# A change to a kernel

A Trainium2 kernel in raw Bass. Each change is traced through the code before it is run; then its result is given, and at the end why.

## The inputs

From the reference program:

~~~python
kernel_name = 'mk_cond_resid_d4_seqx_r4_804f51'
~~~

The reference program's inputs, by name, type and shape:

~~~text
x: float32 [128, 64, 1024]
itok_B_0_15: int32 [128]
itok_B_78_3631: int32 [128]
itok_B_1_7: int32 [128]
itok_B_8_3872: int32 [128]
L0_cond_weights: float32 [16, 64, 64]
L1_cond_log_dt: float32 [64]
L1_cond_C: float32 [64, 64, 2]
L1_cond_log_A_real: float32 [64, 64]
L1_cond_A_imag: float32 [64, 64]
L1_cond_D: float32 [64]
L2_cond_weight: float32 [1024, 1024]
L2_cond_bias: float32 [1024]
L2_cond_lora_a_weights: float32 [8, 16, 1024]
L2_cond_lora_b_weights: float32 [8, 1024, 16]
L2_cond_scaling_factors: float32 [8]
L3_cond_log_dt: float32 [64]
L3_cond_C: float32 [64, 64, 2]
L3_cond_log_A_real: float32 [64, 64]
L3_cond_A_imag: float32 [64, 64]
L3_cond_D: float32 [64]
~~~

## The kernel

This version passes the check below. Parts that the changes do not touch are left out, as marked.

~~~python
import math
from contextlib import ExitStack
import concourse.bass as bass
from concourse import mybir
ALU = mybir.AluOpType
ACT = mybir.ActivationFunctionType
F32 = mybir.dt.float32
F16 = mybir.dt.float16
I32 = mybir.dt.int32
U8 = mybir.dt.uint8
P = 128
B, C, T = 128, 64, 1024
NBLK = T // P
NID, NADAPT, RANK = 16, 8, 16
XS, WS = 32.0, 64.0
FS = XS * WS
PAIRS = B // 2
NXIN = 8
GPAIRS = 4
STEPS = PAIRS // GPAIRS
NXH = 4
NPART = 4
HG = 4
NG = C // HG
TB = 16
CHUNK = TB * TB
NCH = T // CHUNK
TL = TB + 1
CH = 2 * C // NBLK
# ... lines 30 to 32 left out
KROW = P + CHUNK
# ... lines 34 to 40 left out
def at_least(engine, semaphore, value):
    if not (isinstance(value, int) and value <= 0):
        engine.wait_ge(semaphore, value)
def build(nc, x, ids0, len1, ids2, len3, w0, ssm1, ssm3, w2, bias2, lora_a, lora_b, lora_s, out):
    with ExitStack() as ctx:
        def sem(name):
            return ctx.enter_context(nc.semaphore(name))
        def sb(name, shape, dt):
            return ctx.enter_context(nc.sbuf_tensor(name, shape, dt))
        x1_dram = nc.dram_tensor("x1_scratch", [NBLK, P, C, B], F32).ap()
        krow_t = nc.dram_tensor("krow_scratch", [2, C, 2, KROW], F16)
        krow = krow_t.ap()
        tab_dram = nc.dram_tensor("tab_scratch", [2 * NG, P, TAB], F32).ap()
        ps = ctx.enter_context(nc.psum_tensor("ps", [P, 8, 512], F32))
        ident = sb("ident", [P, P], F32)
        w2t = sb("w2t", [P, 2, NBLK, T], F16)
        at = sb("at", [P, 2, NBLK, P], F16)
        bt = sb("bt", [P, 2, T], F16)
        adapter_scale = sb("adapter_scale", [P, B], F32)
# ... lines 60 to 66 stand in the diff
            return v if dt == F32 else v.bitcast(dt)
        x1f = part_of(gbuf, 0, 16).rearrange("p (h k b) -> p h k b", h=HG, k=NBLK)
        prm = part_of(gbuf, 0, 8)
# ... lines 70 to 72 left out
        turn_r = part_of(gbuf, 24.5, 1)
        left_tmp = part_of(gbuf, 25.5, TL / 16)
# ... lines 75 to 82 stand in the diff
        lowf = part_of(gbuf, 32, 2).rearrange("p (h b) -> p h b", h=HG)
        lowh = part_of(gbuf, 34, 1, F16)
        lowl = part_of(gbuf, 35, 1, F16)
        khl = sb("khl", [P, 2 * CHUNK], F16)
# ... lines 87 to 110 stand in the diff
        s3l = area(8, 3, F16).rearrange("p (h k b) -> p h k b", h=HG, k=NCH - 1)
# ... lines 112 to 117 left out
        v32 = area(56, 6).rearrange("p (h n t) -> p h n t", h=HG, n=3)
        past = area(62, 8).rearrange("p (s t) -> p s t", s=2)
        m32 = area(62, 4).rearrange("p (h t) -> p h t", h=HG)
        u32 = area(66, 4).rearrange("p (h t) -> p h t", h=HG)
        uh = area(70, 2, F16)
        ul = area(72, 2, F16)
# ... lines 124 to 128 left out
        outt = area(96, 16).rearrange("p (h t) -> p h t", h=HG)
        x3t = area(112, 8, F16).rearrange("p (q s k t) -> p q s k t", q=2, s=2, k=NBLK)
        vd = (vd1, vd3)
        ut = (ut1, ut3)
        st = ((s1[:, 0], s1[:, 1]), (s3h, s3l))
# ... lines 134 to 139 stand in the diff
        quarter_own = small[:, 3:4]
# ... lines 141 to 145 left out
        len3i = small[:, 8:9].bitcast(I32)
# ... lines 147 to 153 stand in the diff
        consts_loaded = sem("consts_loaded")
        iota_done = sem("iota_done")
        ids_loaded = sem("ids_loaded")
        w0_loaded = sem("w0_loaded")
        ssm_loaded = sem("ssm_loaded")
# ... lines 159 to 161 left out
        params_ready = sem("params_ready")
# ... lines 163 to 168 left out
        tables_ready = sem("tables_ready")
        k_summed = sem("k_summed")
        k_scaled = sem("k_scaled")
        d_added = sem("d_added")
        k_hi = sem("k_hi")
        k_split = sem("k_split")
# ... lines 175 to 196 stand in the diff
        w2_lo = sem("w2_lo")
# ... lines 198 to 203 left out
        g1_turned = sem("g1_turned")
# ... lines 205 to 228 left out
        v_lo = sem("v_lo")
        u_hi = sem("u_hi")
        u_lo = sem("u_lo")
# ... lines 232 to 235 left out
        past_summed = sem("past_summed")
# ... lines 237 to 239 left out
        LOT_B, LOT_A, LOT_W = 0, 1, 2
        x_pairs = x.rearrange("(n q) c t -> (q c) n t", q=2)
        def lot_target(n, part):
            if isinstance(n, int) and n == LOT_B:
                return bt[:, part, :].rearrange("p (m o) -> p m o", m=NBLK)
            if isinstance(n, int) and n == LOT_A:
# ... lines 246 to 255 stand in the diff
            at0 = NLEFT * LEFT + n * HG * TB
            return tab[:, :, at0:at0 + HG * TB].rearrange("p q (r j) -> p q r j", j=TB)
        def four(tile):
            return tile.rearrange("p (q r a) -> p q r a", q=HG, r=HG)
# ... lines 260 to 268 left out
        def _(sp):
            for n, row in enumerate((ids0, len1, ids2)):
                sp.dma_start(ids[:, n, :], row.rearrange("(o b) -> o b", o=1).to_broadcast([P, B])).then_inc(ids_loaded, 16)
            sp.dma_start(len3i, len3.rearrange("(b o) -> b o", o=1)).then_inc(ids_loaded, 16)
            for quarter in range(4):
                cols = slice(quarter * (C * C // 4), (quarter + 1) * (C * C // 4))
                sp.dma_start(w0n[0:NID, cols], w0.rearrange("i c d -> i (c d)")[:, cols]).then_inc(w0_loaded, 16)
# ... lines 276 to 283 stand in the diff
                sp.wait_ge(s0_even_out, (2 * i + k + 1) * (STEPS // 2))
                sp.wait_ge(s0_odd_out, (2 * i + k + 1) * (STEPS // 2))
# ... lines 286 to 295 left out
            stage0(0, True)
# ... lines 297 to 303 stand in the diff
            def load_x1(g, h, half):
                blocks = slice(half * (NBLK // 2), (half + 1) * (NBLK // 2))
                src = x1_dram.rearrange("k p d b -> p d k b")[:, bass.ds(HG * g + h, 1), blocks].rearrange("p o k b -> p (o k) b")
                sp.dma_start(x1f[:, h, blocks], src).then_inc(x1_loaded[h], 16)
            def wait_u(v, g):
                sp.wait_ge(u_lo, made(v, g) + 1)
# ... lines 310 to 373 left out
            for h in range(HG):
                sp.wait_ge(out_stored[h], 16 * NG)
# ... lines 376 to 404 stand in the diff
                return t[:, :, 0:TB].rearrange("p h (a o) -> p h a o", o=1).to_broadcast([P, HG, TB, TB])
# ... lines 406 to 409 left out
            def make_tables(v, g):
# ... lines 411 to 423 left out
                pool.wait_ge(v_parts, 2 * n + 2)
# ... lines 425 to 431 stand in the diff
                at_least(pool, u_lo, n)
                ptt(u4, left_of(v, 3), right_of(v, 1), ALU.mult).then_inc(u_parts, 1)
                pool.wait_ge(u_parts, 2 * n + 2)
                ptt(u4, u4, m4, ALU.add).then_inc(u_made, 1)
            def past_of(g):
                pool.wait_ge(u_lo, made(1, g) + 1)
                for h in range(HG):
# ... lines 439 to 446 stand in the diff
            pool.wait_ge(zeros_ready, 2)
# ... lines 448 to 458 left out
                body(g, True)
# ... lines 460 to 482 stand in the diff
                mm.then_inc(params_turned, 1)
            def sum_k(c):
                pe.wait_ge(tables_ready, c + 1)
                if isinstance(c, int) and c == 0:
# ... lines 487 to 501 stand in the diff
                for m in range(2 * STEPS):
                    n = 2 * STEPS * i + m
# ... lines 504 to 518 stand in the diff
                    if first and k == 0:
                        if step == 0:
                            turn_lot(LOT_B)
# ... lines 522 to 534 stand in the diff
                stage0(i, False)
            sum_k(NBLK - 1)
            pe.wait_ge(s0_even_out, NBLK * STEPS // 2)
            pe.wait_ge(s0_odd_out, NBLK * STEPS // 2)
            x_of = ((x1h, x1l), (x3h, x3l))
            g_of = (g1, g3)
            def states(v, g, k):
                bank = ((7, 6, 7), (4, 5, 4))[v][k]
# ... lines 543 to 550 left out
                else:
                    pe.wait_ge(st_hi[v], (NCH - 1) * g + k)
                    pe.wait_ge(st_lo[v], (NCH - 1) * g + k)
                    pe.wait_ge(v_lo, made(v, g) + 1)
                if v == 0 and k == 1:
                    at_least(pe, s2_out, NBLK * g)
                hi, lo = x_of[v]
                for h in range(HG):
# ... lines 559 to 569 stand in the diff
                if h == 0:
                    pe.wait_ge(g1_turned, g + 1)
# ... lines 572 to 624 left out
            def near3(g, h):
                b0 = 2 * (h % 2)
# ... lines 627 to 631 left out
                    pe.wait_ge(c1_out, conv1_sums_read(g, h))
# ... lines 633 to 643 stand in the diff
                b0 = 2 * (h % 2)
                pe.wait_ge(st_hi[1], (NCH - 1) * (g + 1))
                pe.wait_ge(st_lo[1], (NCH - 1) * (g + 1))
                for k in range(NCH - 1):
                    bank, c0 = b0 + (k + 1) // 2, (k + 1) % 2 * CHUNK
# ... lines 649 to 655 stand in the diff
                if isinstance(g, int) and g == NG - 1:
# ... lines 657 to 659 left out
            pe.wait_ge(w2_hi, LOT_W + NBLK)
# ... lines 661 to 701 left out
                body(g, True)
# ... lines 703 to 723 stand in the diff
                act.dma_start(tab_dram[bass.ds(c * HG, HG)].rearrange("q p n -> p q n"), tab).then_inc(tab_stored, 16)
            for v in range(2):
                rows = slice(v * C, (v + 1) * C)
                log_dt, cc, log_ar, a_imag, dd = ssm[v]
                act.dma_start(prm[rows, 63:64], log_dt.rearrange("(h o) -> h o", o=1)).then_inc(ssm_loaded, 16)
# ... lines 729 to 757 stand in the diff
            def chunk_sines(c, step):
# ... lines 759 to 769 left out
            def scale_k(c):
                act.wait_ge(k_summed, c + 1)
                nc.scalar.activation(kf[0:TB, :], ps[0:TB, 4, 0:CH * TB], ACT.Copy, scale=WS).then_inc(k_scaled, 1)
            def lot_hi(n):
                act.wait_ge(w2_turned, n + 1)
# ... lines 775 to 785 stand in the diff
                    for part in range(NPART):
                        at_least(act, x1_stored[k][part], 16 * i)
                    at_least(act, x1_kept, 2 * i + k - 1)
                act.wait_ge(s0_summed, 2 * STEPS * i + m + 1)
                nc.scalar.activation(xq[:, k, :, 2 * GPAIRS * g:2 * GPAIRS * (g + 1)],
                                     ps[:, m % NXH, :].rearrange("p (b d) -> p d b", d=C), ACT.Copy).then_inc(s0_even_out, 1)
            def stage0(i, first):
# ... lines 793 to 799 stand in the diff
                        copy_even(i, m - 3)
                    elif not first:
                        copy_even(i - 1, 2 * STEPS - 2)
                    if first and k == 0:
                        if step == 0:
                            copy_turned()
                        if step == 1:
# ... lines 807 to 820 stand in the diff
                            scale_k(blk - 1)
# ... lines 822 to 838 left out
            def table_hi(v, g):
# ... lines 840 to 843 left out
                else:
                    at_least(act, c3_summed, HG * g)
# ... lines 846 to 853 stand in the diff
                act.wait_ge(u_made, n + 1)
# ... lines 855 to 859 left out
                elif isinstance(g, int) and g == NG - 1:
                    act.wait_ge(u_turned[1], 32 * g)
# ... lines 862 to 868 stand in the diff
                bank = ((7, 6, 7), (4, 5, 4))[v][k]
                nc.scalar.activation(st[v][0][:, :, k, :], ps[:, bank, :].rearrange("p (h b) -> p h b", h=HG), ACT.Copy,
                                     scale=XS / FS).then_inc(st_hi[v], 1)
# ... lines 872 to 886 left out
            def body(g, more1, more2):
# ... lines 888 to 914 left out
                        state_hi(1, g, k)
# ... lines 916 to 922 stand in the diff
            body(0, True, True)
# ... lines 924 to 928 left out
        def _(dve):
            step = [0]
            def link(ins):
                step[0] += 1
                ins.then_inc(dve_step, 1)
                dve.wait_ge(dve_step, step[0])
            ts, tt, stt = nc.vector.tensor_scalar, nc.vector.tensor_tensor, nc.vector.scalar_tensor_tensor
            dve.wait_ge(iota_done, 3)
            dve.wait_ge(ids_loaded, 64)
# ... lines 938 to 943 stand in the diff
            nc.vector.tensor_copy(steps[:, 0:TB], trow[:, 0:TB])
# ... lines 945 to 980 left out
            tt(t[5], ar, ar, ALU.mult).then_inc(angles_ready, 1)
# ... lines 982 to 997 stand in the diff
                ts(half[:, 0:1], quarter, 0.5, None, ALU.subtract)
                ts(half[:, 1:2], quarter, 0.5, None, ALU.add)
# ... lines 1000 to 1008 stand in the diff
            link(tt(t[1], t[1], tanh, ALU.mult))
# ... lines 1010 to 1032 left out
            nc.vector.tensor_copy(param_block(1)[:, 0:C], col(14))
            nc.vector.tensor_copy(param_block(1)[:, C:2 * C], col(14))
# ... lines 1035 to 1049 stand in the diff
                ins.then_inc(table_step, 1)
                dve.wait_ge(table_step, NLINK * c + n)
            def param(c, n, w):
                return turned[:, n, bass.ds(c * CH, CH)].rearrange("p (q r o) -> p q r o", q=HG, o=1).to_broadcast([P, HG, HG, w])
# ... lines 1054 to 1067 left out
            def adv_angles(c):
                table_link(round_off(left_slot(1), four(angle_l), quarter_adv, half_adv[:, 0:1], half_adv[:, 1:2], c, 10), c, 12)
                tt(four(angle_l), param(c, 0, TL), left_steps, ALU.mult).then_inc(table_angles, 1)
            def combine(c):
                dve.wait_ge(table_sines, c + 1)
                tmp = four(left_tmp)
                tt(right_slot(0), right_slot(0), four(angle_r), ALU.mult)
# ... lines 1075 to 1114 stand in the diff
                    ALU.mult, ALU.subtract).then_inc(w2_lo, 1)
# ... lines 1116 to 1134 left out
            def stage0(i, first):
                for m in range(1, 2 * STEPS, 2):
                    k, step = m // STEPS, m % STEPS // 2
                    blk = 2 * i + k
# ... lines 1139 to 1142 left out
                    if step == 1 and not (first and k == 0):
# ... lines 1144 to 1156 stand in the diff
                            lot_lo(LOT_W)
                    else:
                        if step == 0:
                            combine(blk - 1)
# ... lines 1161 to 1167 stand in the diff
                        right_angles(blk)
# ... lines 1169 to 1178 left out
            def turn_g1(g):
                dve.wait_ge(g1_loaded, 16 * (g + 1))
# ... lines 1181 to 1198 stand in the diff
                dve.wait_ge(st_hi[v], n + 1)
                stt(st[v][1][:, :, k, :], ps[:, bank, :].rearrange("p (h b) -> p h b", h=HG), XS / FS, st[v][0][:, :, k, :],
                    ALU.mult, ALU.subtract).then_inc(st_lo[v], 1)
# ... lines 1202 to 1315 left out
~~~

## The check

Each version is built for the chip and then run in the instruction-level simulator with its race detector on. The run must end, and the outputs must be finite and agree with the reference within bounds. A version can fail by a data race, a semaphore race, a deadlock, NaN or inf, wrong values, a read of memory that it has not written, or a refusal by the build. The simulator fills memory that was never written with NaN and refuses most reads of bytes that still belong to an earlier tile.

## Change 1, to the kernel above

~~~diff
--- before.py
+++ after.py
@@ -60,7 +60,6 @@
         biasx = sb("biasx", [P, NBLK], F32)
         mask1 = sb("mask1", [P, NBLK, B], U8)
         past3 = sb("past3", [P, T], U8)
-        flip = sb("flip", [P, P], F16)
         gbuf = sb("gbuf", [P, 40 * 256], F32)
         def part_of(tile, at_kb, kb, dt=F32):
             v = tile[:, int(at_kb * 256):int((at_kb + kb) * 256)]
@@ -75,8 +74,7 @@
         left_k = part_of(gbuf, 26.75, TL / 16)
         kf = part_of(gbuf, 28, 1)
         turned = part_of(gbuf, 29, 3).rearrange("p (n r) -> p n r", n=6)
-        wrow = part_of(gbuf, 32, 4)
-        wrow_rev = part_of(gbuf, 36, 4)
+        wrow = [part_of(gbuf, 32 + 4 * r, 4) for r in range(2)]
         s1 = part_of(gbuf, 16, 6, F16).rearrange("p (s h k b) -> p s h k b", s=2, h=HG, k=NCH - 1)
         vd3 = part_of(gbuf, 22, 6, F16).rearrange("p (s h n t) -> p s h n t", s=2, h=HG, n=3)
         ut3 = part_of(gbuf, 28, 4, F16).rearrange("p (s m n) -> p s m n", s=2, m=2 * HG)
@@ -87,24 +85,19 @@
         kh, kl = khl[:, 0:CHUNK], khl[:, CHUNK:2 * CHUNK]
         small = sb("small", [P, 64], F32)
         steps = sb("steps", [P, TB + TL], F32)
-        d_row = sb("d_row", [1, 2 * C], F32)
+        d_row = sb("d_row", [TB, 2 * C], F32)
         arena = sb("arena", [P, 120 * 256], F32)
         def area(at_kb, kb, dt=F32):
             return part_of(arena, at_kb, kb, dt)
-        pick = area(0, 32, F16).rearrange("p (n s d) -> p n s d", n=PAIRS, s=2)
+        pick = area(0, 32).rearrange("p (n d) -> p n d", n=PAIRS)
         xin = area(32, 16).rearrange("p (s n t) -> p s n t", s=NXIN, n=GPAIRS)
-        xh = area(48, 4, F16).rearrange("p (s n t) -> p s n t", s=NXH, n=GPAIRS)
-        xl = area(52, 4, F16).rearrange("p (s n t) -> p s n t", s=NXH, n=GPAIRS)
         xq = area(56, 64).rearrange("p (k d b) -> p k d b", k=2, d=C)
         w0n = area(56, 16)
-        w0h = area(72, 8, F16)
-        w0l = area(80, 8, F16)
         trow = area(88, 4)
         trowi = area(92, 4, I32)
         ids = area(96, 1.5, I32).rearrange("p (n b) -> p n b", n=3)
         idf = area(97.5, 1.5).rearrange("p (n b) -> p n b", n=3)
         biasn = area(99, 0.5)
-        bias_rev = area(99.5, 0.5)
         g3 = area(0, 4, F16).rearrange("p (h s t) -> p h s t", h=HG, s=2)
         g1 = area(4, 4, F16).rearrange("p (h s t) -> p h s t", h=HG, s=2)
         g1n = area(8, 4, F16).rearrange("p (h s t) -> p h s t", h=HG, s=2)
@@ -134,6 +127,7 @@
         half_own = small[:, 10:12]
         half_adv = small[:, 12:14]
         act_gate = small[:, 48:49]
+        last_row = small[0:TB, 49:50]
         pcol = small[:, 0:1]
         phase_own = small[:, 1:2]
         phase_adv = small[:, 2:3]
@@ -147,7 +141,7 @@
         pcoli = small[:, 9:10].bitcast(I32)
         tcol = small[:, 16:24]
         tcoli = small[:, 24:32].bitcast(I32)
-        onehot = sb("onehot", [NID, B], F16)
+        onehot = sb("onehot", [NID, B], F32)
         zrow = sb("zrow", [P, P], F32)
         one_xs = sb("one_xs", [P, 1], F32)
         twin = sb("twin", [P, C], F32)
@@ -175,22 +169,16 @@
         krow_stored = sem("krow_stored")
         zeros_ready = sem("zeros_ready")
         w0_ready = sem("w0_ready")
-        w0_hi = sem("w0_hi")
-        w0_lo = sem("w0_lo")
         pick_cleared = sem("pick_cleared")
         pick_summed = sem("pick_summed")
-        pick_hi_copied = sem("pick_hi_copied")
-        pick_lo_copied = sem("pick_lo_copied")
+        pick_copied = sem("pick_copied")
         x_loaded = [sem(f"x_loaded{s}") for s in range(NXIN)]
-        x_hi = sem("x_hi")
-        x_lo = sem("x_lo")
         s0_summed = sem("s0_summed")
         s0_even_out = sem("s0_even_out")
         s0_odd_out = sem("s0_odd_out")
         x1_kept = sem("x1_kept")
         x1_stored = [[sem(f"x1_stored{k}{part}") for part in range(NPART)] for k in range(2)]
-        wrow_loaded = sem("wrow_loaded")
-        w2_rev = sem("w2_rev")
+        wrow_loaded = [sem(f"wrow_loaded{r}") for r in range(2)]
         w2_ready = sem("w2_ready")
         w2_turned = sem("w2_turned")
         w2_hi = sem("w2_hi")
@@ -246,10 +234,9 @@
                 return at[:, part, :, :]
             return w2t[:, part, :, bass.ds((n - LOT_W) * P, P)]
         def turned_tiles(n):
-            tiles = ps[:, 6:8, :].rearrange("p q (m o) -> p (q m) o", m=4)
-            return tiles if isinstance(n, int) and n == LOT_A else tiles[:, :, ::-1]
-        def half_cols(tile, half):
-            return tile[0:NID, :].rearrange("i (c d) -> i c d", d=C)[:, :, half * (C // 2):(half + 1) * (C // 2)]
+            return ps[:, 6:8, :].rearrange("p q (m o) -> p (q m) o", m=4)
+        def row_of(n, parity):
+            return wrow[n if parity is None else parity]
         def left_slot(n):
             return tab[:, :, n * LEFT:(n + 1) * LEFT].rearrange("p q (r a) -> p q r a", a=TL)
         def right_slot(n):
@@ -276,8 +263,7 @@
             def load_x(i, m):
                 k, g = m // STEPS, m % STEPS
                 n = 2 * STEPS * i + m
-                at_least(sp, x_hi, n - NXIN + 1)
-                at_least(sp, x_lo, n - NXIN + 1)
+                at_least(sp, s0_summed, n - NXIN + 1)
                 t0 = (2 * i + k) * P
                 sp.dma_start(xin[:, m % NXIN], x_pairs[:, g * GPAIRS:(g + 1) * GPAIRS, bass.ds(t0, P)]).then_inc(x_loaded[m % NXIN], 16)
             def store_x1(i, k, part):
@@ -297,7 +283,7 @@
             with sp.Fori(1, NBLK // 2) as i:
                 stage0(i, False)
             def load_g(v, g):
-                src = bass.AP(krow_t, (HG * g) * (2 * KROW) + v * (C * 2 * KROW) + 1, [[1, P], [2 * KROW, HG], [KROW, 2], [1, CHUNK]])
+                src = bass.AP(krow_t, (HG * g) * (2 * KROW) + v * (C * 2 * KROW), [[1, P], [2 * KROW, HG], [KROW, 2], [1, CHUNK]])
                 sp.dma_start((g1n, g3)[v], src).then_inc((g1_loaded, g3_loaded)[v], 16)
             def load_tab(v, g):
                 sp.dma_start(tabs[v], tab_dram[bass.ds(NG * v + g, 1)].rearrange("o p n -> (o p) n")).then_inc(tab_loaded[v], 16)
@@ -376,29 +362,17 @@
         @block.gpsimd
         def _(pool):
             nc.gpsimd.iota(pcoli, [[0, 1]], base=0, channel_multiplier=1).then_inc(iota_done, 1)
-            nc.gpsimd.iota(tcoli, [[P, NBLK]], base=P - 1, channel_multiplier=-1).then_inc(iota_done, 1)
+            nc.gpsimd.iota(tcoli, [[P, NBLK]], base=0, channel_multiplier=1).then_inc(iota_done, 1)
             nc.gpsimd.iota(trowi[:, 0:T], [[1, T]], base=0, channel_multiplier=0).then_inc(iota_done, 1)
             nc.gpsimd.memset(ident[:, :], 0.0).then_inc(iota_done, 1)
-            nc.gpsimd.memset(flip[:, :], 0.0).then_inc(iota_done, 1)
-            pool.wait_ge(iota_done, 5)
+            pool.wait_ge(iota_done, 4)
             nc.gpsimd.affine_select(out=ident[:, :], in_=ident[:, :], compare_op=ALU.not_equal, fill=1.0, base=0,
                                     pattern=[[-1, P]], channel_multiplier=1).then_inc(iota_done, 1)
-            nc.gpsimd.affine_select(out=flip[:, :], in_=flip[:, :], compare_op=ALU.not_equal, fill=1.0 / XS, base=-(P - 1),
-                                    pattern=[[1, P]], channel_multiplier=1).then_inc(iota_done, 1)
-            pool.wait_ge(iota_done, 7)
+            pool.wait_ge(iota_done, 5)
             nc.gpsimd.tensor_tensor(twin[:, :], ident[:, 0:C], ident[:, C:2 * C], ALU.add).then_inc(twin_ready, 1)
             nc.gpsimd.memset(zrow[:, :], 0.0).then_inc(zeros_ready, 1)
             nc.gpsimd.memset(one_xs[:, :], 1.0 / XS).then_inc(zeros_ready, 1)
             nc.gpsimd.memset(area(0, 32), 0.0).then_inc(pick_cleared, 1)
-            def split_lo(i, m):
-                pool.wait_ge(x_hi, 2 * STEPS * i + m + 1)
-                nc.gpsimd.tensor_tensor(xl[:, m % NXH, :, ::-1], xin[:, m % NXIN], xh[:, m % NXH, :, ::-1],
-                                        ALU.subtract).then_inc(x_lo, 1)
-            for m in range(2 * STEPS):
-                split_lo(0, m)
-            with pool.Fori(1, NBLK // 2) as i:
-                for m in range(2 * STEPS):
-                    split_lo(i, m)
             ptt = nc.gpsimd.tensor_tensor
             def left_of(v, n):
                 t = tabs[v][:, n * LEFT:(n + 1) * LEFT].rearrange("p (h a) -> p h a", a=TL)
@@ -425,7 +399,7 @@
                 ptt(v4, v4, m4, ALU.add).then_inc(v_made, 1)
                 decay = tabs[v][:, 0:2 * LEFT].rearrange("p (s h a) -> p h s a", s=2, a=TL)[:, :, :, TB:TL].to_broadcast([P, HG, 2, C])
                 eye = twin[:, :].rearrange("p (o s n) -> p o s n", o=1, s=1).to_broadcast([P, HG, 2, C])
-                d4 = (v32[:, :, 2, ::-1] if v == 0 else v32[:, :, 2, :]).rearrange("p h (s n) -> p h s n", s=2)
+                d4 = (v32[:, :, 2, :] if v == 0 else v32[:, :, 2, ::-1]).rearrange("p h (s n) -> p h s n", s=2)
                 ptt(d4, eye, decay, ALU.mult).then_inc(v_made, 1)
                 pool.wait_ge(v_made, 2 * n + 1)
                 ptt(m4, left_of(v, 2), right_of(v, 0), ALU.mult).then_inc(u_parts, 1)
@@ -439,8 +413,8 @@
                     n = HG * g + h
                     pool.wait_ge(x3_turned[h], 32 * (g + 1))
                     at_least(pool, c3_past, n - 1)
-                    nc.gpsimd.tensor_tensor(past[:, h % 2].rearrange("p (k t) -> p k t", k=NBLK), x3t[:, h % 2, 0, :, ::-1],
-                                            x3t[:, h % 2, 1, :, ::-1], ALU.add).then_inc(past_summed, 1)
+                    nc.gpsimd.tensor_tensor(past[:, h % 2].rearrange("p (k t) -> p k t", k=NBLK), x3t[:, h % 2, 0],
+                                            x3t[:, h % 2, 1], ALU.add).then_inc(past_summed, 1)
                     pool.wait_ge(past_summed, n + 1)
                     nc.gpsimd.tensor_tensor(past[:, h % 2], past[:, h % 2], one_xs[:, :].to_broadcast([P, T]),
                                             ALU.mult).then_inc(past_ready, 1)
@@ -460,23 +434,18 @@
             body(NG - 1, False)
         @block.tensor
         def _(pe):
-            for n in range(16):
-                dgroup, part = n // 2, n % 2
-                if n % 8 == 0:
-                    pe.wait_ge(w0_hi, n // 8 + 1)
-                    pe.wait_ge(w0_lo, n // 8 + 1)
-                at_least(pe, (pick_hi_copied, pick_lo_copied)[part], dgroup - 3)
-                src = (w0h, w0l)[part][0:NID, :].rearrange("i (c d) -> i d c", d=C)
+            pe.wait_ge(w0_ready, 1)
+            src = w0n[0:NID, :].rearrange("i (c d) -> i d c", d=C)
+            for dgroup in range(8):
                 for e in range(8):
                     for q in range(2):
-                        mm = nc.tensor.matmul(ps[q * C:(q + 1) * C, n % 8, e * PAIRS:(e + 1) * PAIRS], src[:, 8 * dgroup + e, :],
+                        mm = nc.tensor.matmul(ps[q * C:(q + 1) * C, dgroup, e * PAIRS:(e + 1) * PAIRS], src[:, 8 * dgroup + e, :],
                                               onehot[:, :].rearrange("i (n q) -> i q n", q=2)[:, q, :], start=True, stop=True)
                 mm.then_inc(pick_summed, 1)
-            pe.wait_ge(pick_hi_copied, 8)
-            pe.wait_ge(pick_lo_copied, 8)
+            pe.wait_ge(pick_copied, 8)
             def turn_params():
                 pe.wait_ge(params_ready, 1)
-                nc.tensor.transpose(ps[:, 5, 0:NBLK], bias_rev[0:NBLK, :], ident[0:NBLK, 0:NBLK])
+                nc.tensor.transpose(ps[:, 5, 0:NBLK], biasn[0:NBLK, :], ident[0:NBLK, 0:NBLK])
                 for n in range(6):
                     o = ps[:, 4, n * P:(n + 1) * P] if n < 4 else ps[:, 5, (n - 3) * P:(n - 2) * P]
                     mm = nc.tensor.transpose(o, param_block(n), ident[:, :])
@@ -487,15 +456,18 @@
                     pe.wait_ge(turned_copied, 1)
                 at_least(pe, k_scaled, c)
                 for h in range(CH):
-                    mm = nc.tensor.matmul(ps[0:TB, 4, h * TB:(h + 1) * TB], left_k[:, h * TL:h * TL + TB],
+                    mm = nc.tensor.matmul(ps[0:TB, 4, h * TB:(h + 1) * TB], left_k[:, h * TL + 1:h * TL + TL],
                                           turn_r[:, h * TB:(h + 1) * TB], start=True, stop=True)
                 mm.then_inc(k_summed, 1)
-            def turn_lot(n):
-                pe.wait_ge(w2_ready, n + 1)
+            def turn_lot(n, parity=None):
+                if isinstance(n, int) and n < LOT_W:
+                    pe.wait_ge(wrow_loaded[n], 16 * (NADAPT, 1)[n])
+                else:
+                    pe.wait_ge(w2_ready, n - LOT_W + 1)
                 at_least(pe, w2_hi, n)
                 at_least(pe, w2_lo, n)
                 for m in range(NBLK):
-                    mm = nc.tensor.transpose(ps[:, 6 + m // 4, (m % 4) * P:(m % 4 + 1) * P], wrow_rev[:, m * P:(m + 1) * P],
+                    mm = nc.tensor.transpose(ps[:, 6 + m // 4, (m % 4) * P:(m % 4 + 1) * P], row_of(n, parity)[:, m * P:(m + 1) * P],
                                              ident[:, :])
                 mm.then_inc(w2_turned, 1)
             def stage0(i, first):
@@ -504,15 +476,11 @@
                     s = m % NXH
                     k, step, odd = m // STEPS, m % STEPS // 2, m % 2
                     blk = 2 * i + k
-                    pe.wait_ge(x_hi, n + 1)
-                    pe.wait_ge(x_lo, n + 1)
+                    pe.wait_ge(x_loaded[m % NXIN], 16 * (2 * STEPS // NXIN * i + m // NXIN + 1))
                     at_least(pe, (s0_even_out, s0_odd_out)[odd], STEPS * i + m // 2 - 1)
                     for j in range(GPAIRS):
-                        o = ps[:, s, j * P:(j + 1) * P]
-                        w = pick[:, (m % STEPS) * GPAIRS + j]
-                        nc.tensor.matmul(o, xh[:, s, j, :], w[:, 0, :], start=True, stop=False)
-                        nc.tensor.matmul(o, xh[:, s, j, :], w[:, 1, :], start=False, stop=False)
-                        mm = nc.tensor.matmul(o, xl[:, s, j, :], w[:, 0, :], start=False, stop=True)
+                        mm = nc.tensor.matmul(ps[:, s, j * P:(j + 1) * P], xin[:, m % NXIN, j, :],
+                                              pick[:, (m % STEPS) * GPAIRS + j, :], start=True, stop=True)
                     mm.then_inc(s0_summed, 1)
                     if not odd:
                         continue
@@ -522,13 +490,13 @@
                         if step == 3:
                             turn_lot(LOT_A)
                         if step == 5:
-                            turn_lot(LOT_W)
+                            turn_lot(LOT_W, 0)
                     else:
                         if step == 1:
                             sum_k(blk - 1)
                         if step == 5:
-                            turn_lot(blk + LOT_W)
-            pe.wait_ge(iota_done, 7)
+                            turn_lot(blk + LOT_W, k)
+            pe.wait_ge(iota_done, 5)
             turn_params()
             stage0(0, True)
             with pe.Fori(1, NBLK // 2) as i:
@@ -559,11 +527,11 @@
                     o = ps[:, bank, h * B:(h + 1) * B]
                     for q, (part, xx) in enumerate([(0, hi), (0, lo), (1, hi)]):
                         for blk in range(2):
-                            mm = nc.tensor.matmul(o, ut[v][:, part, 2 * h + 1 - blk, :], xx[:, h, 2 * k + blk, :],
+                            mm = nc.tensor.matmul(o, ut[v][:, part, 2 * h + blk, :], xx[:, h, 2 * k + blk, :],
                                                   start=(q == 0 and blk == 0), stop=(k == 0 and q == 2 and blk == 1))
                     if k:
                         for q, (part, ss) in enumerate([(0, 0), (0, 1), (1, 0)]):
-                            mm = nc.tensor.matmul(o, vd[v][:, part, h, 2, :], st[v][ss][:, h, k - 1, :], start=False, stop=(q == 2))
+                            mm = nc.tensor.matmul(o, vd[v][:, part, h, (2, 0)[v], :], st[v][ss][:, h, k - 1, :], start=False, stop=(q == 2))
                 mm.then_inc(st_summed[v], 1)
             def near1(g, h):
                 b0 = 2 * (h % 2)
@@ -633,11 +601,11 @@
                 else:
                     pe.wait_ge(c3_out, HG * g + h - 1)
                 for j in range(NBLK):
-                    bank, c0 = b0 + j // 4, j % 4 * P
-                    n = CHUNK if j % 2 == 0 else P
+                    bank, c0 = b0 + j // 4, j % 4 // 2 * CHUNK
+                    n, g0 = (CHUNK, 0) if j % 2 == 0 else (P, P)
                     for xx, parts in ((x3h, (0, 1)), (x3l, (0,))):
                         for part in parts:
-                            nc.tensor.matmul(ps[:, bank, c0:c0 + n], xx[:, h, j, :], g3[:, h, part, 0:n],
+                            nc.tensor.matmul(ps[:, bank, c0:c0 + n], xx[:, h, j, :], g3[:, h, part, g0:g0 + n],
                                              start=(j % 4 == 0 and xx is x3h and part == 0), stop=False,
                                              skip_group_check=True)
             def far3(g, h):
@@ -649,7 +617,7 @@
                     for ss, parts in ((0, (0, 1)), (1, (0,))):
                         for part in parts:
                             mm = nc.tensor.matmul(ps[:, bank, c0:c0 + CHUNK], st[1][ss][:, h, k, :],
-                                                  vd[1][:, part, h, 0:2, :].rearrange("p n t -> p (n t)"), start=False, stop=(ss == 1),
+                                                  vd[1][:, part, h, 1:3, :].rearrange("p n t -> p (n t)"), start=False, stop=(ss == 1),
                                                   skip_group_check=True)
                 mm.then_inc(c3_summed, 1)
             def conv1_sums_read(g, h):
@@ -703,21 +671,22 @@
             body(NG - 1, False)
         @block.scalar
         def _(act):
-            def load_lot(n):
-                at_least(act, w2_ready, n)
+            def load_lot(n, parity=None):
+                if not (isinstance(n, int) and n < 2):
+                    act.wait_ge(w2_turned, n - 1)
                 if isinstance(n, int) and n == LOT_B:
                     for a in range(NADAPT):
-                        act.dma_start(wrow.rearrange("p (k a r) -> p k a r", k=NBLK, a=NADAPT)[:, :, a, :],
-                                      lora_b[a].rearrange("(k o) r -> o k r", k=NBLK)).then_inc(wrow_loaded, 16)
+                        act.dma_start(wrow[0].rearrange("p (k a r) -> p k a r", k=NBLK, a=NADAPT)[:, :, a, :],
+                                      lora_b[a].rearrange("(k o) r -> o k r", k=NBLK)).then_inc(wrow_loaded[0], 16)
                 elif isinstance(n, int) and n == LOT_A:
-                    act.dma_start(wrow, lora_a.rearrange("a r i -> (a r) i")).then_inc(wrow_loaded, 16)
+                    act.dma_start(wrow[1], lora_a.rearrange("a r i -> (a r) i")).then_inc(wrow_loaded[1], 16)
                 else:
-                    act.dma_start(wrow, w2[bass.ds((n - LOT_W) * P, P), :]).then_inc(wrow_loaded, 16)
+                    act.dma_start(row_of(n, parity), w2[bass.ds((n - LOT_W) * P, P), :]).then_inc(wrow_loaded[parity], 16)
             def store_k(c):
                 act.wait_ge(k_split, c + 1)
                 rows = krow.rearrange("v h s n -> (v h) s n")[bass.ds(c * CH, CH)]
                 for part, half in enumerate((kh, kl)):
-                    act.dma_start(rows[:, part, P:].rearrange("h (a b) -> a h b", a=TB),
+                    act.dma_start(rows[:, part, 0:CHUNK].rearrange("h (a b) -> a h b", a=TB),
                                   half[0:TB, :].rearrange("a (h b) -> a h b", h=CH)).then_inc(krow_stored, 16)
             def store_tab(c):
                 act.wait_ge(tables_ready, c + 1)
@@ -729,29 +698,26 @@
                 act.dma_start(prm[rows, 64:128], log_ar).then_inc(ssm_loaded, 16)
                 act.dma_start(prm[rows, 128:192], a_imag).then_inc(ssm_loaded, 16)
                 act.dma_start(prm[rows, 192:320], cc.rearrange("h n r -> h (n r)")).then_inc(ssm_loaded, 16)
-                act.dma_start(prm[0:1, 320 + v * C:320 + (v + 1) * C], dd.rearrange("(o h) -> o h", o=1)).then_inc(ssm_loaded, 16)
+                act.dma_start(prm[0:TB, 320 + v * C:320 + (v + 1) * C], dd.rearrange("(o h) -> o h", o=1).to_broadcast([TB, C])).then_inc(ssm_loaded, 16)
             load_lot(LOT_B)
             for a in range(NADAPT):
                 act.dma_start(rank_scale[a * RANK:(a + 1) * RANK, :],
                               lora_s[a:a + 1].rearrange("(o a) -> o a", o=1).to_broadcast([RANK, 1])).then_inc(consts_loaded, 16)
             act.dma_start(biasn[0:NBLK, :], bias2.rearrange("(k o) -> k o", k=NBLK)).then_inc(consts_loaded, 16)
             act.wait_ge(zeros_ready, 1)
-            act.dma_start(krow.rearrange("v h s n -> (v h) s n")[:, :, 0:P],
+            act.dma_start(krow.rearrange("v h s n -> (v h) s n")[:, :, CHUNK:],
                           zrow[:, :].bitcast(F16).rearrange("p (s n) -> p s n", s=2)).then_inc(krow_stored, 16)
             act.wait_ge(angles_ready, 1)
             nc.scalar.activation(prm[:, 704:832], prm[:, 704:832], ACT.Sin).then_inc(sines_ready, 1)
             nc.scalar.activation(prm[:, 832:896], prm[:, 512:576], ACT.Tanh, scale=0.5).then_inc(sines_ready, 1)
-            act.wait_ge(w0_ready, 1)
-            for half in range(2):
-                nc.scalar.activation(half_cols(w0h, half), half_cols(w0n, half), ACT.Copy, scale=FS).then_inc(w0_hi, 1)
             act.wait_ge(pick_cleared, 1)
             for dgroup in range(8):
-                act.wait_ge(pick_summed, 2 * dgroup + 1)
+                act.wait_ge(pick_summed, dgroup + 1)
                 for q in range(2):
                     rows = slice(q * C, (q + 1) * C)
-                    e = nc.scalar.activation(pick[rows, :, 0, q * C + 8 * dgroup:q * C + 8 * dgroup + 8],
-                                             ps[rows, 2 * dgroup % 8, :].rearrange("p (e n) -> p n e", e=8), ACT.Copy)
-                e.then_inc(pick_hi_copied, 1)
+                    e = nc.scalar.activation(pick[rows, :, q * C + 8 * dgroup:q * C + 8 * dgroup + 8],
+                                             ps[rows, dgroup, :].rearrange("p (e n) -> p n e", e=8), ACT.Copy, scale=FS)
+                e.then_inc(pick_copied, 1)
             def copy_turned():
                 act.wait_ge(params_turned, 1)
                 nc.scalar.activation(turned[:, 0:4, :].rearrange("p n r -> p (n r)"), ps[:, 4, :], ACT.Copy).then_inc(turned_copied, 1)
@@ -775,11 +741,6 @@
                 nc.scalar.activation(act_gate, pcol, ACT.Copy)
                 nc.scalar.activation(lot_target(n, 0), turned_tiles(n), ACT.Copy,
                                      scale=WS).then_inc(w2_hi, 1)
-            def split_hi(i, m):
-                n = 2 * STEPS * i + m
-                act.wait_ge(x_loaded[m % NXIN], 16 * (2 * STEPS // NXIN * i + m // NXIN + 1))
-                at_least(act, s0_summed, n - NXH + 1)
-                nc.scalar.activation(xh[:, m % NXH, :, ::-1], xin[:, m % NXIN], ACT.Copy).then_inc(x_hi, 1)
             def copy_even(i, m):
                 k, g = m // STEPS, m % STEPS
                 if g == 0:
@@ -793,7 +754,6 @@
                 for m in range(2 * STEPS):
                     k, step = m // STEPS, m % STEPS // 2
                     blk = 2 * i + k
-                    split_hi(i, m)
                     if m % 2 == 0:
                         continue
                     if m >= 3:
@@ -807,14 +767,14 @@
                             load_lot(LOT_A)
                             lot_hi(LOT_B)
                         if step == 3:
-                            load_lot(LOT_W)
+                            load_lot(LOT_W, 0)
                         if step == 4:
                             lot_hi(LOT_A)
                         if step == 6:
                             lot_hi(LOT_W)
                     else:
                         if step == 0:
-                            load_lot(blk + LOT_W)
+                            load_lot(blk + LOT_W, k)
                         if step == 1:
                             store_tab(blk - 1)
                         if step == 2:
@@ -846,8 +806,8 @@
                 if v == 1 and isinstance(g, int) and g == 0:
                     act.wait_ge(k_split, NBLK)
                     act.wait_ge(tab_stored, 16 * NBLK)
-                vv = vd[v][:, 0].rearrange("p h n t -> p (h n) t")
-                nc.scalar.activation(vv[:, :, ::-1] if v == 0 else vv, v32.rearrange("p h n t -> p (h n) t"), ACT.Copy,
+                vv = vd[v][:, 0].rearrange("p h n t -> p h (n t)")
+                nc.scalar.activation(vv if v == 0 else vv[:, :, ::-1], v32.rearrange("p h n t -> p h (n t)"), ACT.Copy,
                                      scale=WS).then_inc(v_hi, 1)
             def bases_hi(v, g):
                 n = made(v, g)
@@ -862,7 +822,7 @@
                     act.wait_ge(c3_summed, HG * g)
                 else:
                     act.wait_ge(u_turned[0], 32 * (g + 2))
-                nc.scalar.activation(uh, u32.rearrange("p h t -> p (h t)"), ACT.Copy, scale=WS).then_inc(u_hi, 1)
+                nc.scalar.activation(uh.rearrange("p (h t) -> p h t", h=HG)[:, :, ::-1], u32, ACT.Copy, scale=WS).then_inc(u_hi, 1)
             def state_hi(v, g, k):
                 n = (NCH - 1) * g + k
                 act.wait_ge(st_summed[v], n + 1)
@@ -916,7 +876,8 @@
                 for h in range(HG):
                     act.wait_ge(c3_summed, HG * g + h + 1)
                     at_least(act, out_stored[h], 16 * g)
-                    nc.scalar.activation(outt[:, h].rearrange("p (n c) -> p n c", n=2), ps[:, 2 * (h % 2):2 * (h % 2) + 2, :],
+                    nc.scalar.activation(outt[:, h].rearrange("p (m c) -> p m c", m=NCH),
+                                         ps[:, 2 * (h % 2):2 * (h % 2) + 2, :].rearrange("p n (q c) -> p (n q) c", q=2)[:, :, ::-1],
                                          ACT.Copy, scale=1.0 / FS).then_inc(c3_out, 1)
                     if more2:
                         x1_split_hi(g + 2, h)
@@ -938,6 +899,10 @@
             nc.vector.tensor_copy(idf[:, :, :], ids[:, :, :])
             link(nc.vector.tensor_copy(pcol, pcoli))
             ts(onehot[:, :], idf[0:NID, 0, :], pcol[0:NID, :], None, ALU.is_equal)
+            dve.wait_ge(w0_loaded, 64)
+            diag = w0n[0:NID, 0:C * C]
+            diag = bass.AP(diag.tensor, diag.offset, [diag.ap[0], [C + 1, C]])
+            ts(diag, diag, 1.0, None, ALU.add).then_inc(w0_ready, 1)
             nc.vector.tensor_copy(tcol, tcoli)
             nc.vector.tensor_copy(trow[:, :], trowi[:, :])
             link(nc.vector.tensor_copy(len3f, len3i))
@@ -982,16 +947,11 @@
             link(tt(t[4], ai, ai, ALU.mult))
             link(tt(t[4], t[4], t[5], ALU.add))
             link(nc.vector.reciprocal(t[7], t[4]))
-            dve.wait_ge(w0_loaded, 64)
-            diag = w0n[0:NID, 0:C * C]
-            diag = bass.AP(diag.tensor, diag.offset, [diag.ap[0], [C + 1, C]])
-            ts(diag, diag, 1.0, None, ALU.add).then_inc(w0_ready, 1)
             link(ts(rank_adapter, pcol, 1.0 / RANK, -0.5 + 0.5 / RANK, ALU.mult, ALU.add))
             link(ts(rank_adapter, rank_adapter, ROUND, ROUND, ALU.add, ALU.subtract))
             dve.wait_ge(consts_loaded, 16 * (NADAPT + 1))
             link(ts(rank_scale, rank_scale, XS / FS, None, ALU.mult))
             ts(adapter_scale[:, :], idf[:, 2, :], rank_adapter, rank_scale, ALU.is_equal, ALU.mult)
-            nc.vector.tensor_copy(bias_rev[0:NBLK, ::-1], biasn[0:NBLK, :])
             link(ts(quarter_own, pcol, float(C), 0.25, ALU.is_lt, ALU.mult))
             link(ts(quarter_adv, quarter_own, 0.25, None, ALU.add))
             for n, (half, quarter) in enumerate(((half_own, quarter_own), (half_adv, quarter_adv))):
@@ -1000,9 +960,6 @@
             nc.vector.memset(phase_cos, math.pi / 2)
             link(ts(phase_own, quarter_own, 2 * math.pi, None, ALU.mult))
             link(ts(phase_adv, quarter_adv, 2 * math.pi, None, ALU.mult))
-            for half in range(2):
-                dve.wait_ge(w0_hi, half + 1)
-                stt(half_cols(w0l, half), half_cols(w0n, half), FS, half_cols(w0h, half), ALU.mult, ALU.subtract).then_inc(w0_lo, 1)
             dve.wait_ge(sines_ready, 2)
             sin, sinh2, tanh = col(11), col(12), col(13)
             link(ts(t[1], t[6], 1.0, None, ALU.add))
@@ -1035,15 +992,8 @@
             for n, source in ((2, t[13]), (3, t[14]), (4, t[11]), (5, t[12])):
                 ts(param_block(n)[:, 0:C], source, 2.0, None, ALU.mult)
                 ts(param_block(n)[:, C:2 * C], source, -2.0, None, ALU.mult)
-            ts(d_row[0:1, :], prm[0:1, 320:448], 1.0, WS, ALU.add, ALU.mult).then_inc(params_ready, 1)
-            dve.wait_ge(pick_cleared, 1)
-            for dgroup in range(8):
-                dve.wait_ge(pick_summed, 2 * dgroup + 2)
-                for q in range(2):
-                    rows = slice(q * C, (q + 1) * C)
-                    e = nc.vector.tensor_copy(pick[rows, :, 1, q * C + 8 * dgroup:q * C + 8 * dgroup + 8],
-                                              ps[rows, (2 * dgroup + 1) % 8, :].rearrange("p (e n) -> p n e", e=8))
-                e.then_inc(pick_lo_copied, 1)
+            link(ts(last_row, pcol[0:TB, :], float(TB - 1), WS, ALU.is_equal, ALU.mult))
+            ts(d_row[:, :], prm[0:TB, 320:448], 1.0, last_row, ALU.add, ALU.mult).then_inc(params_ready, 1)
             right_steps = steps[:, 0:TB].rearrange("p (q r a) -> p q r a", q=1, r=1).to_broadcast([P, HG, HG, TB])
             left_steps = steps[:, TB:TB + TL].rearrange("p (q r a) -> p q r a", q=1, r=1).to_broadcast([P, HG, HG, TL])
             def table_link(ins, c, n):
@@ -1075,40 +1025,31 @@
                 tt(left_slot(0), left_slot(0), four(angle_l), ALU.mult)
                 table_link(tt(right_slot(1), right_slot(1), four(angle_r), ALU.mult), c, 13)
                 table_link(tt(left_slot(1), left_slot(1), four(angle_l), ALU.mult), c, 14)
-                nc.vector.tensor_copy(four(turn_r)[0:C], right_slot(0)[0:C])
-                nc.vector.tensor_copy(four(turn_r)[C:2 * C], right_slot(1)[C:2 * C])
+                nc.vector.tensor_copy(four(turn_r)[0:C, :, :, ::-1], right_slot(0)[0:C])
+                nc.vector.tensor_copy(four(turn_r)[C:2 * C, :, :, ::-1], right_slot(1)[C:2 * C])
                 tt(left_slot(2), left_slot(0), param(c, 2, TL), ALU.mult)
                 table_link(tt(tmp, left_slot(1), param(c, 3, TL), ALU.mult), c, 15)
                 table_link(tt(left_slot(2), left_slot(2), tmp, ALU.add), c, 16)
                 tt(left_slot(3), left_slot(1), param(c, 2, TL), ALU.mult)
                 table_link(tt(tmp, left_slot(0), param(c, 3, TL), ALU.mult), c, 17)
                 table_link(tt(left_slot(3), left_slot(3), tmp, ALU.subtract), c, 18)
-                tt(four(left_k), left_slot(0), param(c, 4, TL), ALU.mult)
+                tt(four(left_k)[:, :, :, ::-1], left_slot(0), param(c, 4, TL), ALU.mult)
                 table_link(tt(tmp, left_slot(1), param(c, 5, TL), ALU.mult), c, 19)
-                tt(four(left_k), four(left_k), tmp, ALU.add).then_inc(tables_ready, 1)
+                tt(four(left_k), four(left_k), tmp[:, :, :, ::-1], ALU.add).then_inc(tables_ready, 1)
             def split_k(c):
                 dve.wait_ge(k_scaled, c + 1)
                 dve.wait_ge(krow_stored, 32 * c + 16)
-                k0 = kf.rearrange("p (h l) -> p h l", h=CH)[0:1, :, 0]
-                tt(k0, k0, d_row[0:1, bass.ds(c * CH, CH)], ALU.add).then_inc(d_added, 1)
+                k0 = kf.rearrange("p (h l) -> p h l", h=CH)[0:TB, :, TB - 1]
+                tt(k0, k0, d_row[:, bass.ds(c * CH, CH)], ALU.add).then_inc(d_added, 1)
                 dve.wait_ge(d_added, c + 1)
                 nc.vector.tensor_copy(kh[0:TB, :], kf[0:TB, :]).then_inc(k_hi, 1)
                 dve.wait_ge(k_hi, c + 1)
                 tt(kl[0:TB, :], kf[0:TB, :], kh[0:TB, :], ALU.subtract).then_inc(k_split, 1)
-            def lot_ready(n):
-                dve.wait_ge(wrow_loaded, 16 * (NADAPT + n))
-                at_least(dve, w2_turned, n)
-                src = wrow.rearrange("p (m i) -> p m i", m=NBLK)
-                dst = wrow_rev.rearrange("p (m i) -> p m i", m=NBLK)
-                if isinstance(n, int) and n == LOT_B:
-                    nc.vector.tensor_copy(wrow_rev, wrow).then_inc(w2_ready, 1)
-                elif isinstance(n, int) and n == LOT_A:
-                    nc.vector.tensor_copy(dst[:, :, ::-1], src).then_inc(w2_ready, 1)
-                else:
-                    nc.vector.tensor_copy(dst[:, :, ::-1], src).then_inc(w2_rev, 1)
-                    dve.wait_ge(w2_rev, n - LOT_W + 1)
-                    own = wrow_rev[:, bass.ds((n - LOT_W) * P, P)]
-                    stt(own, flip[:, :], XS, own, ALU.mult, ALU.add).then_inc(w2_ready, 1)
+            def lot_ready(i, parity):
+                n = 2 * i + parity + LOT_W
+                dve.wait_ge(wrow_loaded[parity], 16 * (i + 1 + (NADAPT, 1)[parity]))
+                own = wrow[parity][:, bass.ds((n - LOT_W) * P, P)]
+                tt(own, own, ident[:, :], ALU.add).then_inc(w2_ready, 1)
             def lot_lo(n):
                 dve.wait_ge(w2_hi, n + 1)
                 stt(lot_target(n, 1), turned_tiles(n), WS, lot_target(n, 0),
@@ -1144,13 +1085,11 @@
                         keep_x1(*((i, 0) if k else (i - 1, 1)))
                     if first and k == 0:
                         if step == 0:
-                            lot_ready(LOT_B)
                             turned_bias()
                         if step == 2:
-                            lot_ready(LOT_A)
                             lot_lo(LOT_B)
                         if step == 4:
-                            lot_ready(LOT_W)
+                            lot_ready(0, 0)
                         if step == 5:
                             lot_lo(LOT_A)
                         if step == 7:
@@ -1161,7 +1100,7 @@
                         if step == 1 and not (first and blk == 1):
                             lot_lo(blk - 1 + LOT_W)
                         if step == 5:
-                            lot_ready(blk + LOT_W)
+                            lot_ready(i, k)
                         if step == 6:
                             split_k(blk - 1)
                     if step == 2:
@@ -1181,18 +1120,19 @@
                 at_least(dve, c1_summed, HG * g)
                 if isinstance(g, int) and g == 0:
                     dve.wait_ge(s0_summed, NBLK * STEPS)
-                nc.vector.tensor_copy(g1.rearrange("p h s (d t) -> p (h s d) t", t=P)[:, :, ::-1],
-                                      g1n.rearrange("p h s (d t) -> p (h s d) t", t=P)).then_inc(g1_turned, 1)
+                nc.vector.tensor_copy(g1.rearrange("p h s t -> p (h s) t")[:, :, ::-1],
+                                      g1n.rearrange("p h s t -> p (h s) t")).then_inc(g1_turned, 1)
             def table_lo(v, g):
                 n = made(v, g)
                 dve.wait_ge(v_hi, n + 1)
-                hi, lo = [vd[v][:, part].rearrange("p h n t -> p (h n) t") for part in range(2)]
-                if v == 0:
+                hi, lo = [vd[v][:, part].rearrange("p h n t -> p h (n t)") for part in range(2)]
+                if v == 1:
                     hi, lo = hi[:, :, ::-1], lo[:, :, ::-1]
-                stt(lo, v32.rearrange("p h n t -> p (h n) t"), WS, hi, ALU.mult, ALU.subtract).then_inc(v_lo, 1)
+                stt(lo, v32.rearrange("p h n t -> p h (n t)"), WS, hi, ALU.mult, ALU.subtract).then_inc(v_lo, 1)
             def bases_lo(v, g):
                 dve.wait_ge(u_hi, made(v, g) + 1)
-                stt(ul, u32.rearrange("p h t -> p (h t)"), WS, uh, ALU.mult, ALU.subtract).then_inc(u_lo, 1)
+                lo, hi = [u.rearrange("p (h t) -> p h t", h=HG)[:, :, ::-1] for u in (ul, uh)]
+                stt(lo, u32, WS, hi, ALU.mult, ALU.subtract).then_inc(u_lo, 1)
             def state_lo(v, g, k):
                 n = (NCH - 1) * g + k
                 bank = ((7, 6, 7), (4, 5, 4))[v][k]
~~~

### Trace

1. The hunks in order.
 - Buffers: `flip` goes; `wrow` becomes two slots at gbuf 32–36 and 36–40 KB; `pick` becomes F32 [64,128]; `xh`, `xl`, `w0h`, `w0l`, `bias_rev` go; `d_row` has TB rows; `last_row` is `small` column 49; `onehot` becomes F32.
 - Semaphores: x_hi/x_lo, w0_hi/w0_lo, w2_rev go; `pick_copied` and two `wrow_loaded` are new.
 - SP: `load_x` waits on `s0_summed`; `load_g` loses its +1.
 - Pool: `tcoli` runs upward, iota counts shrink, `split_lo` goes, `d4` and `past` change direction.
 - PE: fp32 pick and stage 0, `left_k` columns, `turn_lot` waits, `states`, `near3`, `far3`.
 - ACT: `load_lot`, `store_k`, zeros, `dd` broadcast, pick copy, `table_hi`, `bases_hi`, output copy.
 - DVE: w0 diagonal earlier, `last_row`, reversed `turn_r`/`left_k`, `split_k`, `lot_ready`, `turn_g1`, low halves.

2. Space. `flip` frees 256 bytes per partition and `onehot` grows by 256; `d_row` keeps its bytes per partition. `pick` is 64·128·4 = 32 KB, its old area. Net growth is zero.

3. Pick. Is `onehot` complete when PE passes `pe.wait_ge(w0_ready, 1)`? DVE writes `onehot`, waits `w0_loaded` 64 (four DMAs of 16), then the diagonal `ts` increments `w0_ready`. The Trainium skill states the VectorE queue is strict FIFO, and the diagonal follows `onehot` there. The diagonal increment also covers the loaded w0. Eight dgroups fill banks 0–7 once each, so no bank is rewritten. ACT copies bank dgroup after `pick_summed` dgroup+1 and `pick_cleared`. Each matmul has start and stop, so a later clear of has_written bits in the bank harms no sum. The copy scales by FS, which the old `w0h` did. PE waits `pick_copied` 8 before turn_params touches banks 4 and 5.

4. Stage 0. For m=0, i=0 PE waits x_loaded[0] ≥ 16; m=8 waits 32; i=1, m=0 waits 16·(4+0+1)=80, the fifth load of slot 0. `load_x` of n=8 waits s0_summed ≥ 1, meaning n=0, the previous user, is summed. At the last n=127, it waits 120, so n=119 is done. Lines 286–295, which place the SP stores among loads, are left out; the printed dependencies likely form no cycle: the sums' own waits name only loads and copies of earlier m.
   Time direction: stationary xin[:, slot, j, :] puts natural t on output partitions, and `tcol` is now p+128k, matching.

5. Weight slots. Lot 0: eight DMAs raise wrow_loaded[0] to 128, and PE waits 16·8. Lot 1: wrow_loaded[1] to 16, PE waits 16. Lot 2 goes into slot 0 after w2_turned ≥ 1, so lot 0 has been read; count 144. DVE `lot_ready(0,0)` waits 16·(0+1+8)=144. Lot 3 goes into slot 1 after w2_turned ≥ 2; DVE waits 16·(0+1+1)=32. Last, lot 9 (i=3, k=1): load waits w2_turned ≥ 8, so lot 7 is read; DVE waits 16·5=80 and the DMAs give 16+4·16=80. PE waits w2_ready n−1: 1 for lot 2, 8 for lot 9. Can the lot-2 load satisfy PE's wait for 128 early? No: it is issued only after PE has turned lot 0.
   Deadlock: in the first block PE turns lot 2 at step 5, after ACT's load at step 3, DVE's add at step 4, ACT's `lot_hi(LOT_A)` at step 4 and DVE's `lot_lo(LOT_A)` at step 5. DVE and ACT reach those without that turn.

6. Does DVE read `ident` before Pool finishes it? DVE's own printed wait is iota_done 3. But 144 on wrow_loaded[0] needs ACT past w2_turned ≥ 1, which PE raises after `pe.wait_ge(iota_done, 5)`. The chain closes it: four increments before the select, the fifth its own.

7. Kernel row. Wanted: row[r] = k[255−r], zeros from 256. sum_k at (a,b) uses left_k column a+1 and turn_r column b. left_k[j]=left[16−j], so a+1 gives left[15−a]; turn_r[b]=right[15−b]. Lag is 255−16a−b, and store_k writes it at 16a+b. The `tmp` operand is reversed in the second add, so both terms agree. Lag 0 sits at row 15, column 15; `k0` covers column TB−1 of 16 rows and `last_row` is WS only where pcol is 15. The `dd` broadcast fills 16 rows of prm, so no unwritten row enters as NaN. `last_row` is linked before its use. Lines 141–145 leave some `small` columns unprinted; nothing printed uses 49.

8. `load_g`: G[p,c] = row[p+c] = k[255−c−p]; highest index 127+255=382 < 384. `turn_g1` reverses all 256, giving k[t−p], natural for conv1. For conv3 output column c means t=255−c. near3 j=0 writes 0–255 with G[0:256]. j=1, source offset 128, needs k[127−c−p], which is G column 128+c: `g0=P`, columns c0 to c0+128. j=2,3 do so at c0=256. Start at j%4==0 clears the bank, so j=2 overwrites its cleared columns, as the skill describes, and j=3 adds.

9. State tables. v=1 `table_hi` reverses all 384 of (n t): old slot 2 lands in slot 0, slots 1 and 0 in 1 and 2 reversed. `states` takes `(2, 0)[v]`, far3 takes 1:3: both right, time 255 to 0. `d4` is reversed for v=1 and reversed back by the copy; for v=0 neither reverses. table_lo flips hi and lo alike. `uh` and `ul` are reversed over 256 per h, so block `blk` holds lag 255−s for position s, matching `2 * h + blk`. The output copy reverses each of four 256 chunks, undoing step 8. `past` reads natural x3t.

10. w2: rows o, columns i natural, the identity on `own` columns; the transposed tiles are copied unreversed into w2t, at and bt; the bias comes from `biasn`, loaded before params_ready through `consts_loaded`. All orders agree.

11. Does Pool, without `split_lo`, run too early onto xq's area at 56 KB? The old loop's last waits named only x_hi, not the x1 stores; the make_tables waits (411–423) are left out, and its `left_of` and `right_of` reads come from tables loaded by SP. xin is now read by PE; SP's final `store_x1` waits on s0_even_out and s0_odd_out imply every sum.

12. No fault stands. The riskiest new access is PE's direct read of `wrow` slots while ACT reloads them, closed by `act.wait_ge(w2_turned, n - 1)`. The remaining doubt is in unprinted SP and Pool lines. The forecast is a pass.

Verdict before the run: it passes the check (chance of passing: 83 in 100).

### Result

The version passed the check. It also gave the right result on a Trainium2 chip.

## Why change 1 passed

A near version failed with a semaphore race:

~~~text
SemaphoreRace: PE (I-1177) waits for semaphore $147 wrow_loaded >= 144, which can be met by Activation (I-3991) (incremented it to 144) and also by Activation (I-4000) (incremented it to 160): on hardware the wait may pass after either.
~~~

From that version to this one (the hunks that bear on the fault; 5 others are left out):

~~~diff
--- before.py
+++ after.py
@@ -179,5 +179,5 @@
         x1_kept = sem("x1_kept")
         x1_stored = [[sem(f"x1_stored{k}{part}") for part in range(NPART)] for k in range(2)]
-        wrow_loaded = sem("wrow_loaded")
+        wrow_loaded = [sem(f"wrow_loaded{r}") for r in range(2)]
         w2_ready = sem("w2_ready")
         w2_turned = sem("w2_turned")
@@ -462,5 +462,5 @@
             def turn_lot(n, parity=None):
                 if isinstance(n, int) and n < LOT_W:
-                    pe.wait_ge(wrow_loaded, 16 * (NADAPT + n))
+                    pe.wait_ge(wrow_loaded[n], 16 * (NADAPT, 1)[n])
                 else:
                     pe.wait_ge(w2_ready, n - LOT_W + 1)
@@ -678,9 +678,9 @@
                     for a in range(NADAPT):
                         act.dma_start(wrow[0].rearrange("p (k a r) -> p k a r", k=NBLK, a=NADAPT)[:, :, a, :],
-                                      lora_b[a].rearrange("(k o) r -> o k r", k=NBLK)).then_inc(wrow_loaded, 16)
+                                      lora_b[a].rearrange("(k o) r -> o k r", k=NBLK)).then_inc(wrow_loaded[0], 16)
                 elif isinstance(n, int) and n == LOT_A:
-                    act.dma_start(wrow[1], lora_a.rearrange("a r i -> (a r) i")).then_inc(wrow_loaded, 16)
+                    act.dma_start(wrow[1], lora_a.rearrange("a r i -> (a r) i")).then_inc(wrow_loaded[1], 16)
                 else:
-                    act.dma_start(row_of(n, parity), w2[bass.ds((n - LOT_W) * P, P), :]).then_inc(wrow_loaded, 16)
+                    act.dma_start(row_of(n, parity), w2[bass.ds((n - LOT_W) * P, P), :]).then_inc(wrow_loaded[parity], 16)
             def store_k(c):
                 act.wait_ge(k_split, c + 1)
@@ -1046,7 +1046,8 @@
                 dve.wait_ge(k_hi, c + 1)
                 tt(kl[0:TB, :], kf[0:TB, :], kh[0:TB, :], ALU.subtract).then_inc(k_split, 1)
-            def lot_ready(n, parity=None):
-                dve.wait_ge(wrow_loaded, 16 * (NADAPT + n))
-                own = row_of(n, parity)[:, bass.ds((n - LOT_W) * P, P)]
+            def lot_ready(i, parity):
+                n = 2 * i + parity + LOT_W
+                dve.wait_ge(wrow_loaded[parity], 16 * (i + 1 + (NADAPT, 1)[parity]))
+                own = wrow[parity][:, bass.ds((n - LOT_W) * P, P)]
                 tt(own, own, ident[:, :], ALU.add).then_inc(w2_ready, 1)
             def lot_lo(n):
~~~

The easiest place to break is the count of weight loads. ACT may issue the next load before PE has consumed the previous one, because the guard `act.wait_ge(w2_turned, n - 1)` lets one lot of lead through.

In the near version every load incremented a single `wrow_loaded`. Lot B brings it to 128, lot A to 144, lot W to 160. Lot W needs only w2_turned ≥ 1, so it may be in flight while PE still waits for 144, which is 16·(8+1), for lot A. The message names this: the wait "can be met by" the increment to 144 and by the one to 160. The Trainium skill gives the reason it matters on hardware: a DMA's 16 arrives as partial increments from engines that finish independently, so two in-flight DMAs on one semaphore can fill the count before the first has landed. It asks for one semaphore per in-flight slot.

The passing version has that: `wrow_loaded[r]`, counted per slot. Lot A is alone on slot 1 until lot 3, which waits w2_turned ≥ 2, after PE has passed its wait for 16. Lot 2 on slot 0 waits w2_turned ≥ 1, after PE's wait for 128. For later lots, load n+2 waits w2_turned ≥ n+1, which follows DVE's wait for lot n through `w2_ready`.

The trace in hindsight. The forecast was right. Step 5 decided it: it counts each slot's semaphore (128, 144 and 16, 32, 80) and asks whether lot 2 could meet the wait for 128 early. It does not ask why lot 2 must stay off lot A's semaphore, the pair in the near version's message; step 12 names only the overwriting of `wrow`. Step 4's placing of stores among loads and step 11's account of Pool's start rest on left-out lines. The result settles these doubts for this version: it passed the check and was right on a Trainium2 chip.

To carry over. When one buffer becomes two slots loaded ahead by DMA, check whether the next slot's load can be in flight during a wait for the current one, with nothing ordering it after the current load has landed; if so, on one shared semaphore either load can meet a wait for the current one's count: give each slot its own semaphore and count, or order the next load after the current one has landed.
